# A change to a kernel

A Trainium2 kernel in raw Bass. Each change is traced through the code before it is run; then its result is given, and at the end why.

## The inputs

The reference program's inputs, by name, type and shape:

~~~text
x: float32 [64, 64, 288]
cond_1152: float32 [64, 288]
L0_cond_w_qkv: float32 [288, 864]
L0_cond_b_qkv: float32 [864]
L0_cond_w_proj: float32 [288, 288]
L0_cond_b_proj: float32 [288]
L0_cond_w_fc1: float32 [288, 1152]
L0_cond_b_fc1: float32 [1152]
L0_cond_w_fc2: float32 [1152, 288]
L0_cond_b_fc2: float32 [288]
L0_cond_w_ada: float32 [288, 1728]
L0_cond_b_ada: float32 [1728]
L1_cond_w_adaln: float32 [288, 1728]
L1_cond_b_adaln: float32 [1728]
L1_cond_w_qkv: float32 [288, 864]
L1_cond_b_qkv: float32 [864]
L1_cond_w_proj: float32 [288, 288]
L1_cond_b_proj: float32 [288]
L1_cond_w_gate: float32 [288, 4]
L1_cond_w1: float32 [4, 288, 1152]
L1_cond_b1: float32 [4, 1152]
L1_cond_w2: float32 [4, 1152, 288]
L1_cond_b2: float32 [4, 288]
~~~

## The kernel

This version passes the check below. Parts that the changes do not touch are left out, as marked.

~~~python
import concourse.bass as bass
from concourse import mybir
from contextlib import ExitStack
F32 = mybir.dt.float32
F32R = mybir.dt.float32r
ALU = mybir.AluOpType
ACT = mybir.ActivationFunctionType
AX = mybir.AxisListType
P = 128
NSEQ, SEQ, D = 64, 64, 288
HEADS = 16
HD = D // HEADS
HID = 4 * D
EXPERTS = 4
TILES = NSEQ * SEQ // P
BLK = 2 * P
NB = NSEQ * SEQ // BLK
MCH = HID // P
EPS = 1e-6
LAYERS = 2
PASSES_MLP = 1 + EXPERTS
# ... lines 22 to 28 stand in the diff
DEPTH = ST_GATE
def build(nc, x, cond, w_qkv, b_qkv, w_proj, b_proj, w_up, b_up, w_down, b_down, w_ada, b_ada,
          w_gate, out):
    ctx = ExitStack()
    with ctx:
        def sb(name, shape, dt=F32):
            return ctx.enter_context(nc.sbuf_tensor(name, shape, dt))
        def sem(name):
            return ctx.enter_context(nc.semaphore(name))
        X = sb("X", [P, TILES, D])
        HT = sb("HT", [P, 3, TILES * P])
        hs = [sb(f"hs{i}", [P, 5, BLK], F32R) for i in range(2)]
        ident = sb("ident", [P, P])
# ... lines 42 to 47 stand in the diff
        bqk = [sb(f"bqk{l}", [P, 6]) for l in range(LAYERS)]
        bv = sb("bv", [P, LAYERS, 3])
        bdown_bc = [sb(f"bdown_bc{i}", [P, D]) for i in range(2)]
        bup = [sb(f"bup{i}", [P, MCH]) for i in range(2)]
        logits = sb("logits", [P, TILES, EXPERTS])
        cw = sb("cw", [P, TILES, EXPERTS])
        wg = sb("wg", [P, 3, EXPERTS])
# ... lines 55 to 65 left out
            def take(self, name, shape, dt=F32):
                n = 4
                for k in shape[1:]:
                    n *= k
                t = nc.alloc_sbuf_tensor_at(name, shape, dt, offset=self.at)
                self.at += (n + 31) // 32 * 32
                assert self.at <= top, (name, self.at, top)
                return t
        ctx.enter_context(nc.sbuf_tensor("fence", [P, (top - base) // 4 - 64], F32))
# ... lines 75 to 82 left out
        w1 = [w1a, w1b]
        w1raw = [Region(at_w1b).take("w1a_raw", [P, 5, HID]), Region(base).take("w1b_raw", [P, 5, HID])]
        wrawC = r.take("wrawC", [P, HID])
# ... lines 86 to 93 stand in the diff
        r = Region(base)
        kbd = r.take("kbd", [P, HEADS, BLK])
        qT = [r.take(f"qT{i}", [P, 3, BLK]) for i in range(2)]
        assert r.at <= base + W1_BYTES
        r = Region(base + W1_BYTES)
# ... lines 99 to 105 stand in the diff
        u01 = r.take("u01", [P, 3, P])
# ... lines 107 to 128 stand in the diff
        gemm = [ctx.enter_context(nc.psum_tensor(f"gemm{i}", [P, 512], F32)) for i in range(2)]
# ... lines 130 to 150 stand in the diff
        ot_mm, ot_sb, os_hi, os_lo, pj_mm, y_bias, y_gate, x_attn = map(sem, (
            "ot_mm", "ot_sb", "os_hi", "os_lo", "pj_mm", "y_bias", "y_gate", "x_attn"))
        lg_mm, lg_sb = map(sem, ("lg_mm", "lg_sb"))
# ... lines 154 to 157 left out
        def seven(pe, dst, stationary, moving, w_first):
            for n, (ws, xs, rows) in enumerate(PAIRS):
                a, b = (ws, xs) if w_first else (xs, ws)
                mm = pe.matmul(dst, stationary(a, rows), moving(b, rows),
                               start=(n == 0), stop=(n == len(PAIRS) - 1))
            return mm
# ... lines 164 to 169 left out
        for ph in range(7):
# ... lines 171 to 183 left out
        SLICES = 3
        SPLIT = 2 * SLICES
        SCOLS = HID // SLICES
        def split_w1_hi(act, ph, c):
            w5, cs = w1[ph % 2], slice(c * SCOLS, (c + 1) * SCOLS)
            if c == 0:
                act.wait_ge(w1_in, W1_IN[ph + 1])
            act.activation(w5[:, 0:2, cs], w1raw[ph % 2][:, 2:4, cs], ACT.Copy).then_inc(w_hi, 1)
            act.activation(w5[0:3 * TAIL, 4, cs], wrawC[0:3 * TAIL, cs], ACT.Copy).then_inc(w_hi, 1)
        def split_w1_lo(dve, ph, c):
            w5, cs = w1[ph % 2], slice(c * SCOLS, (c + 1) * SCOLS)
            if c == 0:
                dve.wait_ge(w1_in, W1_IN[ph + 1])
            dve.wait_ge(w_hi, SPLIT * ph + 2 * c + 1)
            dve.tensor_tensor(w5[:, 2:4, cs], w1raw[ph % 2][:, 2:4, cs], w5[:, 0:2, cs].bitcast(F32),
                              ALU.subtract).then_inc(w_lo, 1)
            dve.wait_ge(w_hi, SPLIT * ph + 2 * c + 2)
            low = w5[2 * TAIL:3 * TAIL, 4, cs]
            dve.tensor_tensor(low, wrawC[2 * TAIL:3 * TAIL, cs], low.bitcast(F32), ALU.subtract).then_inc(w_lo, 1)
        def load_mlp_bias(sp, g):
            sp.dma_start(bup[g % 2][:, :], b_up[g].rearrange("(m p) -> p m", p=P),
# ... lines 205 to 232 stand in the diff
                pool.memset(head_mask[:, :], 1.0).then_inc(const_done, 1)
                pool.memset(bv[:, :, :], 0.0).then_inc(const_done, 1)
                pool.memset(mhalf[:, :], -0.5).then_inc(const_done, 1)
# ... lines 236 to 239 left out
                for h0, h1 in GROUPS:
# ... lines 241 to 245 left out
                    pool.affine_select(out=part, in_=part, compare_op=ALU.is_ge, fill=0.0,
                                       base=HD - 1, pattern=[[HD, h1 - h0]], channel_multiplier=-1).then_inc(const_done, 1)
                    n += 1
            @block.scalar
# ... lines 250 to 271 stand in the diff
                pe.wait_ge(silu_done, 1)
                for s, (c0, c1) in enumerate(((0, P), (P, 2 * P), (2 * P, D))):
                    mm = pe.transpose(scores[0:c1 - c0, s * NSEQ:(s + 1) * NSEQ], scond[:, c0:c1], ident[0:NSEQ, 0:NSEQ])
# ... lines 275 to 326 stand in the diff
            return ap.rearrange("p (s q k) -> p s q k", s=3, q=2)
        def seq_mod(l, v, b, t):
            return mods[l][:, v, :, bass.ds(4 * b + 2 * t, 2)].unsqueeze(3).to_broadcast([P, 3, 2, SEQ])
# ... lines 330 to 334 left out
        def attention(l):
# ... lines 336 to 341 left out
            def steps(eng, body, after={}):
                for s in range(DEPTH):
                    body(s // 2, s % 2, [0 <= s - k for k in range(nstage)])
                    if s in after:
                        after[s]()
                with eng.Fori(DEPTH // 2, NB // 2) as h:
                    for par in range(2):
                        body(h, par, [True] * nstage)
                for s in range(NB, NB + DEPTH):
                    body(s // 2, s % 2, [s - k < NB for k in range(nstage)])
                    if s in after:
                        after[s]()
            def blk(h, par, k):
                return 2 * h + (par - k), (par - k) % 2
# ... lines 356 to 364 left out
                        return
# ... lines 366 to 372 stand in the diff
                        for par in range(2):
# ... lines 374 to 381 left out
                def _(pool):
# ... lines 383 to 398 left out
                    def body(h, par, live):
# ... lines 400 to 416 left out
                        if live[ST_PROJ]:
                            b, _ = blk(h, par, ST_PROJ)
                            for t in range(2):
                                ts = slice(t * P, (t + 1) * P)
                                pool.wait_ge(os_hi, 4 * L + 4 * b + 2 * t + 2)
                                pool.tensor_tensor(os5[:, 2:4, ts], oT[t][:, 0:2, :],
                                                   os5[:, 0:2, ts].bitcast(F32), ALU.subtract).then_inc(os_lo, 1)
                                pool.wait_ge(os_lo, 4 * L + 4 * b + 2 * t + 1)
# ... lines 425 to 431 stand in the diff
                                pool.wait_ge(y_bias, 2 * L + 2 * b + t + 1)
                                pool.tensor_tensor(y[t][:, :], y[t][:, :], gate_bc[i][:, t, :], ALU.mult).then_inc(y_gate, 1)
                                pool.wait_ge(y_gate, 2 * L + 2 * b + t + 1)
                                pool.tensor_tensor(tile(b, t), tile(b, t), y[t][:, :], ALU.add).then_inc(x_attn, 1)
                        if live[ST_LN2]:
                            shift(1, blk(h, par, ST_LN2)[0])
# ... lines 438 to 443 stand in the diff
                            b, _ = blk(h, par, ST_PV)
# ... lines 445 to 450 left out
                        if live[ST_QK]:
                            b, i = blk(h, par, ST_QK)
                            ge(act, v_mm, 2 * L + 2 * (b - 2) + 2)
                            for t in range(2):
# ... lines 455 to 457 left out
                                act.activation(hs[i][0:3 * TAIL, 4, ts], u[0][t][0:3 * TAIL, 2, :], ACT.Copy).then_inc(h_hi, 1)
                        def exps(t):
                            b, _ = blk(h, par, ST_SCORE)
# ... lines 461 to 473 stand in the diff
                        if live[ST_PROJ]:
                            b, _ = blk(h, par, ST_PROJ)
# ... lines 476 to 481 left out
                        if live[ST_GATE]:
                            b, _ = blk(h, par, ST_GATE)
                            for t in range(2):
                                act.wait_ge(ln_v[1], 2 * L + 2 * b + t + 1)
                                act.activation(HT[:, :, bass.ds(b * BLK + t * P, P)], u[1][t][:, :, :], ACT.Copy).then_inc(ht_done, 1)
# ... lines 487 to 502 stand in the diff
                                vals = gemm[t][:, 0:D].rearrange("p (h o d) -> p h o d", o=2, d=HD)
                                for half in range(2):
                                    for odd in range(2):
                                        act.activation(
# ... lines 507 to 522 stand in the diff
                            rows = P if s < 2 else 3 * TAIL
                            dve.tensor_scalar(bvB[0:rows, s, :], onesr[0:rows, :], bv[0:rows, l, s:s + 1], None, ALU.mult).then_inc(bv_done, 1)
# ... lines 525 to 573 left out
                    def body(h, par, live):
# ... lines 575 to 589 left out
                        if live[ST_PV]:
                            b, _ = blk(h, par, ST_PV)
                            for t in range(2):
# ... lines 593 to 600 left out
                                dve.tensor_copy(o[t][:, D:XCOLS].rearrange("p (r c) -> p r c", r=REP - 1),
# ... lines 602 to 614 stand in the diff
                                dve.wait_ge(lg_mm, 2 * b + t + 1)
                                dve.tensor_copy(logits[:, bass.ds(2 * b + t, 1), :].rearrange("p o e -> p (o e)"),
# ... lines 617 to 625 left out
                        if live[ST_LN2]:
                            ln_scale(1, blk(h, par, ST_LN2)[0])
# ... lines 628 to 642 stand in the diff
                            mm = pe.matmul(tbank[0][:, 0:D], bvB[0:rows, s, :], w5[0:rows, ws, 3 * D:HID].bitcast(F32),
# ... lines 644 to 647 left out
                    def transposes(src, dst):
                        for s in range(3):
                            mm = pe.transpose(dst[:, s * P:(s + 1) * P], src[:, s * P:(s + 1) * P], ident[:, :])
                        return mm
                    def score(h, par, t):
# ... lines 653 to 660 stand in the diff
                                mm = pe.matmul(scores[half * SEQ:(half + 1) * SEQ, h0 * SEQ:h1 * SEQ],
                                               qT[i][0:M, g, js], kbd[0:M, h0:h1, js], start=True, stop=True)
# ... lines 663 to 673 left out
                    def body(h, par, live):
# ... lines 675 to 688 left out
                        if live[ST_PV]:
                            b, i = blk(h, par, ST_PV)
                            pe.wait_ge(v_sb, 8 * L + 8 * b + 8)
                            for t in range(2):
# ... lines 693 to 699 left out
                                mm.then_inc(pv_mm, 1)
# ... lines 701 to 714 stand in the diff
                                pe.wait_ge(ln_v[1], 2 * L + 2 * b + t + 1)
# ... lines 716 to 719 left out
                                mm.then_inc(lg_mm, 1)
# ... lines 721 to 727 stand in the diff
                        if live[ST_PROJ]:
                            b, _ = blk(h, par, ST_PROJ)
# ... lines 730 to 742 left out
                        if live[ST_LN2]:
                            b, _ = blk(h, par, ST_LN2)
                            for t in range(2):
# ... lines 746 to 752 stand in the diff
                for g in passes:
                    body(g, 0, 0)
                    body(g, 1, 1)
                    body(g, 2, 0)
                    with eng.Fori(2, NB // 2) as h:
                        body(g, 2 * h - 1, 1)
                        body(g, 2 * h, 0)
                    body(g, NB - 1, 1)
# ... lines 761 to 770 left out
            with nc.Block() as block:
# ... lines 772 to 807 left out
                def _(pool):
                    for g in passes:
                        N = NB * g
# ... lines 811 to 817 left out
                def _(act):
                    def split(g, b, i):
                        N = NB * g
                        ge(act, f1_mm, MCH * N + MCH * (b - 1))
                        cols = bass.ds(b * BLK, BLK)
# ... lines 823 to 828 stand in the diff
                            act.wait_ge(bias_in, 32 * (g + 1))
                            act.wait_ge(wdn_in, 16 * (g + 1))
                        for m in range(MCH):
                            n = MCH * NB * g + MCH * b + m
                            act.wait_ge(f1_mm, n + 1)
                            ge(act, g_lo, n - 2)
# ... lines 835 to 847 left out
                def _(dve):
                    def split(g, b, i):
                        N = NB * g
# ... lines 851 to 872 left out
                    def body(g, b, i):
                        first = isinstance(b, int) and b == 0
                        for m in range(MCH):
# ... lines 876 to 887 left out
                            if splits_next(g, b, m):
                                split_w1_lo(dve, phase_of_mlp(g) + 1, m // SLICES)
                            if m == 2:
                                if isinstance(b, int) and b == 1:
                                    dve.wait_ge(bias_in, 32 * (g + 1))
                                if before(g, b):
                                    evacuate(*before(g, b), 1 - i)
                            if m == 5 and behind(g, b):
                                split(*behind(g, b), 1 - i)
                    steps(dve, body)
                    evacuate(passes[-1], NB - 1, 1)
                @block.tensor
                def _(pe):
# ... lines 901 to 908 left out
                    def down(g, b, i, m):
                        N = NB * g
# ... lines 911 to 935 left out
        def routing(dve, m):
            def link(op):
# ... lines 938 to 964 stand in the diff
        mlp(list(range(1, PASSES_MLP)))
# ... lines 966 to 981 left out
    w1 = given("w1", L1_cond_w1)
# ... lines 983 to 1005 left out
~~~

## The check

Each version is built for the chip and then run in the instruction-level simulator with its race detector on. The run must end, and the outputs must be finite and agree with the reference within bounds. A version can fail by a data race, a semaphore race, a deadlock, NaN or inf, wrong values, a read of memory that it has not written, or a refusal by the build. The simulator fills memory that was never written with NaN and refuses most reads of bytes that still belong to an earlier tile. The race detector takes semaphore waits and drains, with what follows from them, as order. Queue order serves between TensorE's matmuls and transposes, except in the row-tile case below; on another engine it does not order a compute instruction's write after an earlier compute instruction's read, whatever the distance. It also counts as data races, when nothing orders them, two engines on one PSUM bank and 32-partition quadrant, reads included; two matmuls from different row tiles of one tiling mode into one bank and quadrant; and two Pool instructions in which different Q7 cores both read or both write the same 16 partitions, the cores being counted from each operand's start partition. A wait on an engine's compute instruction covers its earlier compute instructions. Most reads of SBUF or PSUM bytes last written under another tensor's name are refused, padding included.

## Change 1, to the kernel above

~~~diff
--- before.py
+++ after.py
@@ -22,7 +22,15 @@
 TAIL = D - 2 * P
 REP = P // TAIL
 XCOLS = 3 * P
-GROUPS = [(0, 6), (6, 11), (11, 16)]
+GROUPS = [(0, 7), (7, 14), (14, 16)]
+KEYS2 = 64
+M2 = KEYS2 + (GROUPS[2][1] - GROUPS[2][0]) * HD
+K_, Q_ = 1, 0
+QK_ITEMS = [[(K_, 0, 0)], [(K_, 1, 0)], [(Q_, 0, 0)], [(Q_, 1, 0)], [(K_, 2, KEYS2), (Q_, 2, 0)]]
+QK_SB = [0, 1, 2, 3, 4, 6]
+KBD_DVE = [(0, 7), (7, 8)]
+KBD_POOL = (8, 11)
+KBD_ACT = list(range(11, HEADS))
 PAIRS = [(0, 0, P), (1, 1, P), (0, 2, P), (1, 3, P), (2, 0, P), (3, 1, P), (4, 4, 3 * TAIL)]
 VW = HD + 1
 ST_LN1, ST_QK, ST_SCORE, ST_PV, ST_PROJ, ST_LN2, ST_GATE = range(7)
@@ -42,6 +50,7 @@
         mods = [sb(f"mods{l}", [P, 4, 3, NSEQ]) for l in range(LAYERS)]
         head_mask = sb("head_mask", [P, HEADS])
         mhalf = sb("mhalf", [P, 2])
+        warm = sb("warm", [P, 2])
         gate_bc = [sb(f"gate_bc{i}", [P, 2, D]) for i in range(2)]
         y = [sb(f"y{t}", [P, D]) for t in range(2)]
         bproj_bc = [sb(f"bproj_bc{l}", [P, D]) for l in range(LAYERS)]
@@ -86,8 +95,9 @@
         gel = [r.take(f"gel{i}", [P, BLK]) for i in range(3)]
         gelu_hi = [r.take(f"gelu_hi{i}", [P, BLK], F32R) for i in range(3)]
         gelu_lo = [r.take(f"gelu_lo{i}", [P, BLK], F32R) for i in range(3)]
-        rank = r.take("rank", [P, EXPERTS, TILES])
-        cmp = r.take("cmp", [P, TILES])
+        rank = r.take("rank", [P, TILES, EXPERTS])
+        cmp = r.take("cmp", [P, TILES, EXPERTS])
+        ncmp = r.take("ncmp", [P, TILES])
         lmax = r.take("lmax", [P, TILES])
         esel = r.take("esel", [P, TILES, EXPERTS])
         esum = r.take("esum", [P, TILES])
@@ -99,7 +109,7 @@
         kT = r.take("kT", [P, 3, BLK])
         vbd = [r.take(f"vbd{i}", [P, 4, HEADS // 2, 2 * VW]) for i in range(2)]
         os5 = r.take("os5", [P, 5, BLK], F32R)
-        u00 = r.take("u00", [P, 3, P])
+        wqk2 = r.take("wqk2", [P, 5, M2], F32R)
         assert r.at <= base + W1_BYTES + 2 * WDN_BYTES
         r = Region(base + W1_BYTES + 2 * WDN_BYTES)
         prob = [r.take(f"prob{t}", [P, HEADS, SEQ]) for t in range(2)]
@@ -107,22 +117,23 @@
         assert r.at <= at_w1b
         r = Region(at_rest)
         probT = [r.take(f"probT{t}", [P, 8 * P]) for t in range(2)]
-        u = [[u00, u01], [r.take(f"u1{t}", [P, 3, P]) for t in range(2)]]
+        u = [[r.take("u00", [P, 3, P]), u01], [r.take(f"u1{t}", [P, 3, P]) for t in range(2)]]
         o = [r.take(f"o{t}", [P, XCOLS]) for t in range(2)]
         oT = [r.take(f"oT{t}", [P, 3, P]) for t in range(2)]
         r = Region(r.at - 2 * 4 * 3 * P)
         bvB = r.take("bvB", [P, 3, P])
         onesr = r.take("onesr", [P, P])
         r = Region(base)
-        wada = [r.take(f"wada{l}", [P, 3, 6 * D]) for l in range(LAYERS)]
+        wada0 = r.take("wada0", [P, 3, 6 * D])
         cnd = r.take("cnd", [NSEQ, D])
         scond = r.take("scond", [NSEQ, D])
         scT = r.take("scT", [P, 3, NSEQ])
         assert r.at <= at_w1b
-        ada = [HT[0:NSEQ, 0, 6 * D * l:6 * D * (l + 1)] for l in range(LAYERS)]
-        adaC = [HT[0:NSEQ, 1, 4 * P * l:4 * P * (l + 1)].rearrange("b (v r c) -> b v r c", v=4, r=REP)
+        free = HT[:, :, :].rearrange("p s n -> p (s n)")
+        wada = [wada0, free[:, 0:3 * 6 * D].rearrange("p (s n) -> p s n", s=3)]
+        ada = [free[0:NSEQ, (18 + 6 * l) * D:(24 + 6 * l) * D] for l in range(LAYERS)]
+        adaC = [free[0:NSEQ, 30 * D + 4 * P * l:30 * D + 4 * P * (l + 1)].rearrange("b (v r c) -> b v r c", v=4, r=REP)
                 for l in range(LAYERS)]
-        bada = [HT[0:NSEQ, 2, 6 * D * l:6 * D * (l + 1)] for l in range(LAYERS)]
         gates_d = nc.dram_tensor("gates_d", (LAYERS, 2, NSEQ, D), F32).ap()
         scores = ctx.enter_context(nc.psum_tensor("scores", [P, 1024], F32))
         probT_ps = ctx.enter_context(nc.psum_tensor("probT_ps", [P, 1024], F32))
@@ -130,21 +141,22 @@
         tbank = [ctx.enter_context(nc.psum_tensor(f"tbank{i}", [P, 512], F32)) for i in range(2)]
         up_ps = [scores[:, 0:BLK], scores[:, 512:512 + BLK], probT_ps[:, 0:BLK]]
         down_ps = [[gemm[0], gemm[1]], [tbank[0], tbank[1]]]
-        x_first, x_rest, cond_in, small_in, gates_out = map(sem, (
-            "x_first", "x_rest", "cond_in", "small_in", "gates_out"))
+        x_first, x_rest, cond_in = map(sem, ("x_first", "x_rest", "cond_in"))
+        small_in = [sem(f"small_in{l}") for l in range(LAYERS)]
+        gates_out = [sem(f"gates_out{l}") for l in range(LAYERS)]
         wada_in = [sem(f"wada_in{l}") for l in range(LAYERS)]
         w1_in, wdn_in, bias_in, out_done = map(sem, ("w1_in", "wdn_in", "bias_in", "out_done"))
         gate_in = [sem(f"gate_in{i}") for i in range(2)]
         const_done, silu_done, silu_mm, silu_sb = map(sem, ("const_done", "silu_done", "silu_mm", "silu_sb"))
         ada_mm, ada_sb, adaC_sb, mods_mm, mods_sb = map(sem, ("ada_mm", "ada_sb", "adaC_sb", "mods_mm", "mods_sb"))
-        w_hi, w_lo, wd_hi, wd_lo, bv_done, bv_mm, bp_done, vbd_init = map(sem, (
-            "w_hi", "w_lo", "wd_hi", "wd_lo", "bv_done", "bv_mm", "bp_done", "vbd_init"))
+        w_hi, w_lo, wd_hi, wd_lo, w2_done, bv_done, bv_mm, bp_done, vbd_init = map(sem, (
+            "w_hi", "w_lo", "wd_hi", "wd_lo", "w2_done", "bv_done", "bv_mm", "bp_done", "vbd_init"))
         ln_stats, ln_mv, ln_ve, ln_rstd, ln_xn, ln_T, ln_u, ln_v = (
             [sem(f"{n}{k}") for k in range(2)] for n in (
                 "ln_stats", "ln_mv", "ln_ve", "ln_rstd", "ln_xn", "ln_T", "ln_u", "ln_v"))
         h_hi, h_lo, ht_done = map(sem, ("h_hi", "h_lo", "ht_done"))
-        qk_mm, qk_sb, v_mm, v_sb, kbd_done, kbd_act = map(sem, (
-            "qk_mm", "qk_sb", "v_mm", "v_sb", "kbd_done", "kbd_act"))
+        qk_mm, qk_sb, v_mm, v_sb, kbd_done, kbd_act, kbd_pool = map(sem, (
+            "qk_mm", "qk_sb", "v_mm", "v_sb", "kbd_done", "kbd_act", "kbd_pool"))
         s_mm, s_max, s_sub, s_exp = map(sem, ("s_mm", "s_max", "s_sub", "s_exp"))
         pt_mm, pt_sb, pv_mm, o_rec, o_norm, o_full = map(sem, (
             "pt_mm", "pt_sb", "pv_mm", "o_rec", "o_norm", "o_full"))
@@ -205,28 +217,72 @@
                          allow_slow_non_contiguous=True).then_inc(bias_in, 16)
             sp.dma_start(bdown_bc[g % 2][:, :], b_down[g].unsqueeze(0).to_broadcast([P, D])).then_inc(bias_in, 16)
         NADA = 6 * D // 4
-        ada_ps = [gemm[0], gemm[1], tbank[0], tbank[1]]
-        SMALL = 2 + LAYERS * (6 + 4 + 1)
+        ada_ps = [[gemm[0], gemm[1], tbank[0], tbank[1]],
+                  [probT_ps[:, 0:512], probT_ps[:, 512:1024], scores[:, 512:1024], scores[:, 0:512]]]
+        mods_ps = [gemm, tbank]
+        SMALL = 6 + 4 + 1
+        def load_ada(sp, l):
+            sp.dma_start(wada[l][:, 0:2, :], w_ada[l][0:2 * P, :].rearrange("(s p) n -> p s n", p=P)).then_inc(wada_in[l], 16)
+            sp.dma_start(wada[l][0:TAIL, 2, :], w_ada[l][2 * P:D, :]).then_inc(wada_in[l], 16)
+            sp.dma_start(ada[l], b_ada[l].unsqueeze(0).to_broadcast([NSEQ, 6 * D])).then_inc(wada_in[l], 16)
+        def load_x(sp, q, done):
+            sp.dma_start(X[:, 8 * q:8 * q + 8, :],
+                         x[1024 * q:1024 * q + 1024, :].rearrange("(t p) c -> p t c", p=P)).then_inc(done, 16)
+        def store_gates(sp, l):
+            sp.wait_ge(ada_sb, 4 * l + 4)
+            for q in range(2):
+                c0 = (2 + 3 * q) * D
+                sp.dma_start(gates_d[l, q], ada[l][:, c0:c0 + D]).then_inc(gates_out[l], 16)
+        def ada_product(pe, l, j):
+            if j == 0:
+                pe.wait_ge(wada_in[l], 48)
+            for k, rows in enumerate((P, P, TAIL)):
+                mm = pe.matmul(ada_ps[l][j][0:NSEQ, 0:NADA], scT[0:rows, k, :], wada[l][0:rows, k, j * NADA:(j + 1) * NADA],
+                               start=(k == 0), stop=(k == 2))
+            mm.then_inc(ada_mm, 1)
+        def ada_bias(dve, l, j):
+            cs = slice(j * NADA, (j + 1) * NADA)
+            if j == 0:
+                dve.wait_ge(wada_in[l], 48)
+            dve.wait_ge(ada_mm, 4 * l + j + 1)
+            dve.tensor_tensor(ada[l][:, cs], ada_ps[l][j][0:NSEQ, 0:NADA], ada[l][:, cs], ALU.add).then_inc(ada_sb, 1)
+        def repeat_tails(dve, l):
+            dve.wait_ge(ada_sb, 4 * l + 4)
+            for v, part in enumerate((0, 1, 3, 4)):
+                c0 = part * D + 2 * P
+                dve.tensor_copy(adaC[l][:, v, :, :], ada[l][:, c0:c0 + TAIL].unsqueeze(1).to_broadcast([NSEQ, REP, TAIL])).then_inc(adaC_sb, 1)
+        def mods_transposes(pe, l):
+            pe.wait_ge(ada_sb, 4 * l + 4)
+            pe.wait_ge(adaC_sb, 4 * l + 4)
+            for v, part in enumerate((0, 1, 3, 4)):
+                for s in range(3):
+                    c0 = (3 * (v % 2) + s) * NSEQ
+                    src = (ada[l][:, part * D + s * P:part * D + (s + 1) * P] if s < 2 else
+                           adaC[l][:, v, :, :].rearrange("b r c -> b (r c)"))
+                    mm = pe.transpose(mods_ps[l][v // 2][:, c0:c0 + NSEQ], src, ident[0:NSEQ, 0:NSEQ])
+                mm.then_inc(mods_mm, 1)
+        def mods_copy(dve, l):
+            for v in range(4):
+                dve.wait_ge(mods_mm, 4 * l + v // 2 * 2 + 2)
+                c0 = 3 * (v % 2) * NSEQ
+                src = mods_ps[l][v // 2][:, c0:c0 + 3 * NSEQ].rearrange("p (s b) -> p s b", s=3)
+                if v % 2:
+                    dve.tensor_scalar(mods[l][:, v, :, :], src, 1.0, None, ALU.add).then_inc(mods_sb, 1)
+                else:
+                    dve.tensor_copy(mods[l][:, v, :, :], src).then_inc(mods_sb, 1)
         with nc.Block() as block:
             @block.sync
             def _(sp):
                 sp.dma_start(cnd[:, :], cond).then_inc(cond_in, 16)
-                for l in range(LAYERS):
-                    sp.dma_start(wada[l][:, 0:2, :], w_ada[l][0:2 * P, :].rearrange("(s p) n -> p s n", p=P)).then_inc(wada_in[l], 16)
-                    sp.dma_start(wada[l][0:TAIL, 2, :], w_ada[l][2 * P:D, :]).then_inc(wada_in[l], 16)
-                    sp.dma_start(bada[l], b_ada[l].unsqueeze(0).to_broadcast([NSEQ, 6 * D])).then_inc(wada_in[l], 16)
+                load_ada(sp, 0)
+                load_ada(sp, 1)
                 load_w1(sp, 0)
                 load_w1C(sp, 0)
-                for q in range(4):
-                    sp.dma_start(X[:, 8 * q:8 * q + 8, :],
-                                 x[1024 * q:1024 * q + 1024, :].rearrange("(t p) c -> p t c", p=P)).then_inc(x_rest if q else x_first, 16)
+                load_x(sp, 0, x_first)
+                for q in range(1, 4):
+                    load_x(sp, q, x_rest)
                 for l in range(LAYERS):
-                    sp.wait_ge(ada_sb, 4 * l + 4)
-                    for q in range(2):
-                        c0 = (2 + 3 * q) * D
-                        sp.dma_start(gates_d[l, q], ada[l][:, c0:c0 + D]).then_inc(gates_out, 16)
-                sp.wait_ge(small_in, 16 * SMALL)
-                sp.wait_ge(bias_in, 64)
+                    store_gates(sp, l)
             @block.gpsimd
             def _(pool):
                 pool.memset(ident[:, :], 0.0).then_inc(const_done, 1)
@@ -250,22 +306,23 @@
             def _(act):
                 act.wait_ge(cond_in, 16)
                 act.activation(scond[:, :], cnd[:, :], ACT.Silu).then_inc(silu_done, 1)
+                for c in range(SLICES):
+                    split_w1_hi(act, 0, c)
                 act.wait_ge(const_done, 4)
-                act.dma_start(wg[:, 0:2, :], w_gate[0:2 * P, :].rearrange("(s p) n -> p s n", p=P)).then_inc(small_in, 16)
-                act.dma_start(wg[0:TAIL, 2, :], w_gate[2 * P:D, :]).then_inc(small_in, 16)
                 for l in range(LAYERS):
                     for g, (h0, h1) in enumerate(GROUPS):
                         for q in range(2):
-                            act.dma_start(bqk[l][0:(h1 - h0) * HD, 3 * (1 - q) + g:3 * (1 - q) + g + 1],
-                                           b_qkv[l][q * D + h0 * HD:q * D + h1 * HD].unsqueeze(1)).then_inc(small_in, 16)
+                            p0 = KEYS2 if q == K_ and g == 2 else 0
+                            act.dma_start(bqk[l][p0:p0 + (h1 - h0) * HD, 3 * q + g:3 * q + g + 1],
+                                           b_qkv[l][q * D + h0 * HD:q * D + h1 * HD].unsqueeze(1)).then_inc(small_in[l], 16)
                     for s, p0, rows in ((0, 0, P), (1, 0, P), (2, 0, TAIL), (2, 2 * TAIL, TAIL)):
                         c0 = 2 * D + s * P
-                        act.dma_start(bv[p0:p0 + rows, l, s:s + 1], b_qkv[l][c0:c0 + rows].unsqueeze(1)).then_inc(small_in, 16)
-                    act.dma_start(bproj_bc[l][:, :], b_proj[l].unsqueeze(0).to_broadcast([P, D])).then_inc(small_in, 16)
+                        act.dma_start(bv[p0:p0 + rows, l, s:s + 1], b_qkv[l][c0:c0 + rows].unsqueeze(1)).then_inc(small_in[l], 16)
+                    act.dma_start(bproj_bc[l][:, :], b_proj[l].unsqueeze(0).to_broadcast([P, D])).then_inc(small_in[l], 16)
+                act.dma_start(wg[:, 0:2, :], w_gate[0:2 * P, :].rearrange("(s p) n -> p s n", p=P)).then_inc(small_in[1], 16)
+                act.dma_start(wg[0:TAIL, 2, :], w_gate[2 * P:D, :]).then_inc(small_in[1], 16)
                 load_mlp_bias(act, 0)
                 load_mlp_bias(act, 1)
-                for c in range(SLICES):
-                    split_w1_hi(act, 0, c)
             @block.tensor
             def _(pe):
                 pe.wait_ge(const_done, 11)
@@ -275,52 +332,33 @@
                 mm.then_inc(silu_mm, 1)
                 pe.wait_ge(silu_sb, 1)
                 for l in range(LAYERS):
-                    pe.wait_ge(wada_in[l], 48)
                     for j in range(4):
-                        if l:
-                            pe.wait_ge(ada_sb, j + 1)
-                        for k, rows in enumerate((P, P, TAIL)):
-                            mm = pe.matmul(ada_ps[j][0:NSEQ, 0:NADA], scT[0:rows, k, :], wada[l][0:rows, k, j * NADA:(j + 1) * NADA],
-                                           start=(k == 0), stop=(k == 2))
-                        mm.then_inc(ada_mm, 1)
-                    pe.wait_ge(adaC_sb, 4 * l + 4)
-                    for v, part in enumerate((0, 1, 3, 4)):
-                        if l and v % 2 == 0:
-                            pe.wait_ge(mods_sb, 2 + v)
-                        for s in range(3):
-                            c0 = (v // 2) * 512 + (3 * (v % 2) + s) * NSEQ
-                            src = (ada[l][:, part * D + s * P:part * D + (s + 1) * P] if s < 2 else
-                                   adaC[l][:, v, :, :].rearrange("b r c -> b (r c)"))
-                            mm = pe.transpose(scores[:, c0:c0 + NSEQ], src, ident[0:NSEQ, 0:NSEQ])
-                        mm.then_inc(mods_mm, 1)
+                        ada_product(pe, l, j)
+                for l in range(LAYERS):
+                    mods_transposes(pe, l)
             @block.vector
             def _(dve):
                 dve.wait_ge(silu_mm, 1)
                 dve.tensor_copy(scT[:, 0:2, :], scores[:, 0:2 * NSEQ].rearrange("p (s b) -> p s b", s=2))
                 dve.tensor_copy(scT[0:TAIL, 2, :], scores[0:TAIL, 2 * NSEQ:3 * NSEQ]).then_inc(silu_sb, 1)
                 for l in range(LAYERS):
-                    dve.wait_ge(wada_in[l], 48)
                     for j in range(4):
-                        cs = slice(j * NADA, (j + 1) * NADA)
-                        dve.wait_ge(ada_mm, 4 * l + j + 1)
-                        dve.tensor_tensor(ada[l][:, cs], ada_ps[j][0:NSEQ, 0:NADA], bada[l][:, cs], ALU.add).then_inc(ada_sb, 1)
-                    dve.wait_ge(ada_sb, 4 * l + 4)
-                    for v, part in enumerate((0, 1, 3, 4)):
-                        c0 = part * D + 2 * P
-                        dve.tensor_copy(adaC[l][:, v, :, :], ada[l][:, c0:c0 + TAIL].unsqueeze(1).to_broadcast([NSEQ, REP, TAIL])).then_inc(adaC_sb, 1)
-                    for v in range(4):
-                        dve.wait_ge(mods_mm, 4 * l + v // 2 * 2 + 2)
-                        c0 = (v // 2) * 512 + 3 * (v % 2) * NSEQ
-                        src = scores[:, c0:c0 + 3 * NSEQ].rearrange("p (s b) -> p s b", s=3)
-                        if v % 2:
-                            dve.tensor_scalar(mods[l][:, v, :, :], src, 1.0, None, ALU.add).then_inc(mods_sb, 1)
-                        else:
-                            dve.tensor_copy(mods[l][:, v, :, :], src).then_inc(mods_sb, 1)
+                        ada_bias(dve, l, j)
+                    repeat_tails(dve, l)
+                for l in range(LAYERS):
+                    mods_copy(dve, l)
                 for c in range(SLICES):
                     split_w1_lo(dve, 0, c)
         def ge(eng, s, value):
             if not isinstance(value, int) or value > 0:
                 eng.wait_ge(s, value)
+        def group_of(head):
+            return next(g for g, (h0, h1) in enumerate(GROUPS) if h0 <= head < h1)
+        def mask_heads(eng, h0, h1):
+            g = group_of(h0)
+            M, nh = (GROUPS[g][1] - GROUPS[g][0]) * HD, h1 - h0
+            return eng.tensor_tensor(kbd[0:M, h0:h1, :], kT[0:M, g, :].unsqueeze(1).to_broadcast([M, nh, BLK]),
+                                     head_mask[0:M, h0:h1].unsqueeze(2).to_broadcast([M, nh, BLK]), ALU.mult)
         def tile(b, t):
             return X[:, bass.ds(2 * b + t, 1), :].rearrange("p o c -> p (o c)")
         def slots(ap):
@@ -366,7 +404,7 @@
             with nc.Block() as block:
                 @block.sync
                 def _(sp):
-                    sp.wait_ge(gates_out, 32 * LAYERS)
+                    sp.wait_ge(gates_out[l], 32)
                     gate_load(sp, l, 0, 0, 0)
                     gate_load(sp, l, 0, 1, 1)
                     with sp.Fori(1, NB // 2) as h:
@@ -425,7 +463,13 @@
                                 pool.tensor_tensor(os5[TAIL:2 * TAIL, 4, ts], oT[t][TAIL:2 * TAIL, 2, :],
                                                    os5[TAIL:2 * TAIL, 4, ts].bitcast(F32), ALU.subtract).then_inc(os_lo, 1)
                                 pool.wait_ge(os_lo, 4 * L + 4 * b + 2 * t + 2)
-                            g, i = blk(h, par, ST_PROJ)
+                        if live[ST_QK]:
+                            b, _ = blk(h, par, ST_QK)
+                            pool.wait_ge(qk_sb, 6 * L + 6 * b + QK_SB[2])
+                            ge(pool, s_mm, 2 * L + 2 * (b - 1) + 2)
+                            mask_heads(pool, *KBD_POOL).then_inc(kbd_pool, 1)
+                        if live[ST_PROJ]:
+                            b, i = blk(h, par, ST_PROJ)
                             for t in range(2):
                                 if t == 0:
                                     pool.wait_ge(gate_in[i], 256 * ph + 32 * (h + (par - ST_PROJ) // 2) + 32)
@@ -438,6 +482,12 @@
                     steps(pool, body)
                 @block.scalar
                 def _(act):
+                    act.activation(warm[:, 0:1], mhalf[:, 0:1], ACT.Exp)
+                    c0 = GROUPS[2][0] * HD
+                    for slots_, rows in ((slice(0, 4), P), (slice(4, 5), 3 * TAIL)):
+                        act.activation(wqk2[0:rows, slots_, 0:KEYS2], w1[0][0:rows, slots_, c0:c0 + KEYS2].bitcast(F32), ACT.Copy).then_inc(w2_done, 1)
+                        act.activation(wqk2[0:rows, slots_, KEYS2:M2], w1[0][0:rows, slots_, D + c0:2 * D].bitcast(F32), ACT.Copy).then_inc(w2_done, 1)
+                    act.wait_ge(small_in[l], 16 * SMALL + 32 * l)
                     act.wait_ge(vbd_init, 6 * (l + 1))
                     def body(h, par, live):
                         if live[ST_PV]:
@@ -461,13 +511,15 @@
                             act.wait_ge(s_sub, 2 * L + 2 * b + t + 1)
                             act.activation(prob[t][:, :, :], prob[t][:, :, :], ACT.Exp, scale=float(HD) ** -0.5).then_inc(s_exp, 1)
                         def mask_keys(b, first, end):
-                            h0, h1 = GROUPS[2]
-                            M = (h1 - h0) * HD
                             if first == 0:
                                 ge(act, s_mm, 2 * L + 2 * (b - 1) + 2)
-                                act.wait_ge(qk_sb, 6 * L + 6 * b + 3)
-                            for n in range(h0 + first, h0 + end):
-                                act.activation(kbd[0:M, n, :], kT[0:M, 2, :], ACT.Copy,
+                                act.wait_ge(qk_sb, 6 * L + 6 * b + QK_SB[2])
+                            if first == 3:
+                                act.wait_ge(qk_sb, 6 * L + 6 * b + QK_SB[5])
+                            for n in KBD_ACT[first:end]:
+                                g = group_of(n)
+                                M = (GROUPS[g][1] - GROUPS[g][0]) * HD
+                                act.activation(kbd[0:M, n, :], kT[0:M, g, :], ACT.Copy,
                                                scale=head_mask[0:M, n:n + 1]).then_inc(kbd_act, 1)
                         if live[ST_SCORE]:
                             exps(0)
@@ -487,16 +539,18 @@
                         if live[ST_QK]:
                             b, i = blk(h, par, ST_QK)
                             ge(act, s_mm, 2 * L + 2 * (b - 2) + 2)
-                            for n in range(6):
-                                g = n % 3
-                                M = (GROUPS[g][1] - GROUPS[g][0]) * HD
+                            ge(act, kbd_pool, L + b)
+                            for n, item in enumerate(QK_ITEMS):
+                                act.wait_ge(qk_mm, 5 * L + 5 * b + n + 1)
                                 if n < 2:
-                                    ge(act, kbd_done, 2 * L + 2 * (b - 1) + g + 1)
-                                act.wait_ge(qk_mm, 6 * L + 6 * b + n + 1)
-                                dst = qT[i][0:M, g, :] if n >= 3 else kT[0:M, g, :]
-                                act.activation(dst, gemm[n % 2][0:M, 0:BLK], ACT.Identity, bias=bqk[l][0:M, n:n + 1]).then_inc(qk_sb, 1)
-                                if n >= 3:
-                                    mask_keys(b, n - 3, n - 2)
+                                    ge(act, kbd_done, 2 * L + 2 * (b - 1) + n + 1)
+                                for q, g, p0 in item:
+                                    M = (GROUPS[g][1] - GROUPS[g][0]) * HD
+                                    dst = (qT[i] if q == Q_ else kT)[0:M, g, :]
+                                    act.activation(dst, gemm[(n + 1) % 2][p0:p0 + M, 0:BLK], ACT.Identity,
+                                                   bias=bqk[l][p0:p0 + M, 3 * q + g:3 * q + g + 1]).then_inc(qk_sb, 1)
+                                if n in (2, 3):
+                                    mask_keys(b, n - 2, n - 1)
                             ge(act, pv_mm, 2 * L + 2 * (b - 2) + 2)
                             for t in range(2):
                                 act.wait_ge(v_mm, 2 * L + 2 * b + t + 1)
@@ -507,16 +561,22 @@
                                             vbd[i][odd * SEQ:(odd + 1) * SEQ, 2 * t + half, :, odd * VW:odd * VW + HD],
                                             vals[half * SEQ:(half + 1) * SEQ, :, odd, :], ACT.Copy).then_inc(v_sb, 1)
                         if live[ST_QK]:
-                            mask_keys(b, 3, 5)
+                            mask_keys(b, 2, 3)
+                            mask_keys(b, 3, len(KBD_ACT))
                         if live[ST_SCORE]:
                             exps(1)
                     def next_weights():
                         for c in range(SLICES):
                             split_w1_hi(act, ph + 1, c)
-                    steps(act, body, {NB + ST_PROJ - 1: next_weights})
+                    def ada_out_of_HT():
+                        if l == 0:
+                            act.wait_ge(gates_out[0], 32)
+                            act.wait_ge(gates_out[1], 32)
+                    steps(act, body, {DEPTH - 1: ada_out_of_HT, NB + ST_PROJ - 1: next_weights})
                 @block.vector
                 def _(dve):
                     def value_bias():
+                        dve.wait_ge(small_in[l], 16 * SMALL + 32 * l)
                         dve.memset(onesr[:, :], 1.0).then_inc(bv_done, 1)
                         dve.wait_ge(bv_done, 4 * l + 1)
                         for s in range(3):
@@ -602,13 +662,10 @@
                                                 o[t][:, 2 * P:D].unsqueeze(1).to_broadcast([P, REP - 1, TAIL])).then_inc(o_full, 1)
                         if live[ST_QK]:
                             b, _ = blk(h, par, ST_QK)
-                            for g, (h0, h1) in enumerate(GROUPS[:2]):
-                                M, nh = (h1 - h0) * HD, h1 - h0
-                                dve.wait_ge(qk_sb, 6 * L + 6 * b + g + 1)
+                            for g, (h0, h1) in enumerate(KBD_DVE):
+                                dve.wait_ge(qk_sb, 6 * L + 6 * b + QK_SB[g + 1])
                                 ge(dve, s_mm, 2 * L + 2 * (b - 1) + 2)
-                                dve.tensor_tensor(kbd[0:M, h0:h1, :], kT[0:M, g, :].unsqueeze(1).to_broadcast([M, nh, BLK]),
-                                                  head_mask[0:M, h0:h1].unsqueeze(2).to_broadcast([M, nh, BLK]),
-                                                  ALU.mult).then_inc(kbd_done, 1)
+                                mask_heads(dve, h0, h1).then_inc(kbd_done, 1)
                         if l and live[ST_GATE]:
                             b, _ = blk(h, par, ST_GATE)
                             for t in range(2):
@@ -628,15 +685,19 @@
                     def rest_of_x():
                         if l == 0:
                             dve.wait_ge(x_rest, 48)
-                    def next_weights():
-                        for c in range(SLICES):
-                            split_w1_lo(dve, ph + 1, c)
+                    def next_weights(c):
+                        return lambda: split_w1_lo(dve, ph + 1, c)
                     if l == 0:
                         dve.wait_ge(x_first, 16)
-                    steps(dve, body, {0: value_bias, 1: proj_bias, 3: rest_of_x, NB + ST_PROJ - 1: next_weights})
+                    value_bias()
+                    after = {1: proj_bias, 3: rest_of_x}
+                    for c in range(SLICES):
+                        after[NB + ST_PROJ - 1 + c] = next_weights(c)
+                    steps(dve, body, after)
                 @block.tensor
                 def _(pe):
                     w5 = w1[0]
+                    pe.wait_ge(w2_done, 4 * (l + 1))
                     def proj_bias():
                         pe.wait_ge(bv_done, 4 * l + 4)
                         for n, (s, ws, rows) in enumerate(((0, 0, P), (0, 2, P), (1, 1, P), (1, 3, P), (2, 4, 3 * TAIL))):
@@ -653,8 +714,9 @@
                         b, i = blk(h, par, ST_SCORE)
                         ge(pe, s_sub, 2 * L + 2 * b + t)
                         pe.wait_ge(kbd_done, 2 * L + 2 * b + 2)
-                        pe.wait_ge(kbd_act, 5 * L + 5 * b + 5)
-                        for g, h0, h1 in ((0, 0, 6), (1, 6, 8), (1, 8, 11), (2, 11, 16)):
+                        pe.wait_ge(kbd_act, len(KBD_ACT) * (L + b + 1))
+                        pe.wait_ge(kbd_pool, L + b + 1)
+                        for g, h0, h1 in ((0, 0, 7), (1, 7, 8), (1, 8, 14), (2, 14, 16)):
                             M = (GROUPS[g][1] - GROUPS[g][0]) * HD
                             for half in range(2):
                                 js = slice((2 * t + half) * SEQ, (2 * t + half + 1) * SEQ)
@@ -701,14 +763,19 @@
                         if live[ST_QK]:
                             b, i = blk(h, par, ST_QK)
                             pe.wait_ge(h_lo, 4 * L + 4 * b + 4)
-                            for n in range(6):
-                                h0, h1 = GROUPS[n % 3]
-                                M = (h1 - h0) * HD
-                                c0 = (1 - n // 3) * D + h0 * HD
+                            for n, item in enumerate(QK_ITEMS):
                                 if n >= 2:
-                                    pe.wait_ge(qk_sb, 6 * L + 6 * b + n - 1)
-                                seven(pe, gemm[n % 2][0:M, 0:BLK], lambda s, r: w5[0:r, s, c0:c0 + M],
-                                      lambda s, r: hs[i][0:r, s, :], True).then_inc(qk_mm, 1)
+                                    pe.wait_ge(qk_sb, 6 * L + 6 * b + QK_SB[n - 1])
+                                q, g, _ = item[0]
+                                h0, h1 = GROUPS[g]
+                                M, c0 = (h1 - h0) * HD, q * D + h0 * HD
+                                if len(item) == 1:
+                                    mm = seven(pe, gemm[(n + 1) % 2][0:M, 0:BLK], lambda s, r: w5[0:r, s, c0:c0 + M],
+                                               lambda s, r: hs[i][0:r, s, :], True)
+                                else:
+                                    mm = seven(pe, gemm[(n + 1) % 2][0:M2, 0:BLK], lambda s, r: wqk2[0:r, s, :],
+                                               lambda s, r: hs[i][0:r, s, :], True)
+                                mm.then_inc(qk_mm, 1)
                         if l and live[ST_GATE]:
                             b, _ = blk(h, par, ST_GATE)
                             for t in range(2):
@@ -721,7 +788,7 @@
                         if live[ST_QK]:
                             b, i = blk(h, par, ST_QK)
                             for t in range(2):
-                                pe.wait_ge(qk_sb, 6 * L + 6 * b + 4 + t + 1)
+                                pe.wait_ge(qk_sb, 6 * L + 6 * b + QK_SB[4 + t])
                                 ts = slice(t * P, (t + 1) * P)
                                 seven(pe, gemm[t][:, 0:D], lambda s, r: hs[i][0:r, s, ts],
                                       lambda s, r: w5[0:r, s, 2 * D:3 * D], False).then_inc(v_mm, 1)
@@ -746,7 +813,7 @@
                                 pe.wait_ge(ln_xn[1], 4 * L + 4 * b + 2 * t + 2)
                                 tbank_free(pe, h, par, live, LN2, t)
                                 transposes(u[1][t][:, :, :].rearrange("p s k -> p (s k)"), tbank[t]).then_inc(ln_T[1], 1)
-                    steps(pe, body, {1: proj_bias, 2: proj_bias_read})
+                    steps(pe, body, {0: proj_bias, 2: proj_bias_read})
         def mlp(passes):
             l = min(passes[0], 1)
             def steps(eng, body):
@@ -823,6 +890,7 @@
                         act.activation(hs[i][:, 0:2, :], HT[:, 0:2, cols], ACT.Copy).then_inc(m_hi, 1)
                         act.activation(hs[i][0:3 * TAIL, 4, :], HT[0:3 * TAIL, 2, cols], ACT.Copy).then_inc(m_hi, 1)
                     split(passes[0], 0, 0)
+                    act.activation(warm[:, 1:2], mhalf[:, 1:2], ACT.Gelu_apprx_tanh)
                     def body(g, b, i):
                         first = isinstance(b, int) and b == 0
                         if first:
@@ -938,27 +1006,28 @@
                 op.then_inc(route_step, 1)
                 route_steps[0] += 1
                 dve.wait_ge(route_step, route_steps[0])
-            lg = [logits[:, :, e] for e in range(EXPERTS)]
             if m == 0:
                 link(dve.tensor_reduce(out=lmax[:, :], in_=logits[:, :, :], axis=AX.X, op=ALU.max))
                 dve.tensor_tensor(esel[:, :, :], logits[:, :, :], lmax[:, :].unsqueeze(2).to_broadcast([P, TILES, EXPERTS]),
                                   ALU.subtract).then_inc(route, 1)
                 link(dve.memset(rank[:, :, :], 0.0))
-            elif m <= EXPERTS:
-                e = m - 1
-                for j in range(EXPERTS):
-                    if j != e:
-                        link(dve.tensor_tensor(cmp[:, :], lg[j], lg[e], ALU.is_ge if j < e else ALU.is_gt))
-                        link(dve.tensor_tensor(rank[:, e, :], rank[:, e, :], cmp[:, :], ALU.add))
-            elif m in (6, 7):
+            elif m < EXPERTS:
+                j = m - 1
+                n = EXPERTS - 1 - j
+                wins = cmp[:, :, 0:n]
+                link(dve.tensor_tensor(wins, logits[:, :, j:j + 1].to_broadcast([P, TILES, n]), logits[:, :, j + 1:EXPERTS], ALU.is_ge))
+                link(dve.tensor_tensor(rank[:, :, j + 1:EXPERTS], rank[:, :, j + 1:EXPERTS], wins, ALU.add))
+                link(dve.tensor_reduce(out=ncmp[:, :], in_=wins, axis=AX.X, op=ALU.add))
+                link(dve.tensor_tensor(rank[:, :, j], rank[:, :, j], ncmp[:, :], ALU.subtract))
+            elif m in (5, 6):
                 dve.wait_ge(route_e, 1)
-                for e in (2 * (m - 6), 2 * (m - 6) + 1):
-                    link(dve.tensor_scalar(cmp[:, :], rank[:, e, :], 2.0, None, ALU.is_lt))
-                    link(dve.tensor_tensor(esel[:, :, e], esel[:, :, e], cmp[:, :], ALU.mult))
+                for e in (2 * (m - 5), 2 * (m - 5) + 1):
+                    link(dve.tensor_scalar(ncmp[:, :], rank[:, :, e], 2.0 - (EXPERTS - 1 - e), None, ALU.is_lt))
+                    link(dve.tensor_tensor(esel[:, :, e], esel[:, :, e], ncmp[:, :], ALU.mult))
             elif m == 8:
                 link(dve.tensor_reduce(out=esum[:, :], in_=esel[:, :, :], axis=AX.X, op=ALU.add))
-                link(dve.reciprocal(cmp[:, :], esum[:, :]))
-                link(dve.tensor_tensor(cw[:, :, :], esel[:, :, :], cmp[:, :].unsqueeze(2).to_broadcast([P, TILES, EXPERTS]), ALU.mult))
+                link(dve.reciprocal(lmax[:, :], esum[:, :]))
+                link(dve.tensor_tensor(cw[:, :, :], esel[:, :, :], lmax[:, :].unsqueeze(2).to_broadcast([P, TILES, EXPERTS]), ALU.mult))
         attention(0)
         mlp([0])
         attention(1)
~~~

### Trace

1. Hunks in order.
- Constants: GROUPS becomes 7/7/2 heads; new KEYS2=64, M2=100, QK_ITEMS, QK_SB; masking is shared by DVE, Pool and Act.
- `warm` is added; `rank`, `cmp`, `ncmp` are reshaped.
- `wqk2` takes the place of `u00`, which moves to the rest region.
- `wada[1]`, `ada`, `adaC` move into HT; `bada` goes.
- `small_in` and `gates_out` are split per layer; `w2_done` and `kbd_pool` are new.
- Setup: helper functions, new PSUM banks, Act's split moved ahead of its DMAs; sync loses its waits on `small_in` and `bias_in`.
- Attention: `gates_out[l]`, Pool mask, `wqk2` copies, five QK items, `ada_out_of_HT`, `value_bias` earlier, DVE split spread over steps, PE `proj_bias` after step 0.
- MLP: a warm-up Gelu. Routing: pairwise wins.

2. QK shapes. HD=18, so groups 0 and 1 have 126 rows and group 2 has 36. c0=252. `wqk2` columns 0:64 take w1 columns 252:316 (36 query columns and 28 unused), and columns 64:100 take 540:576. The output rows 0:36 are Q, 64:100 are K. The bias DMA uses p0=64 and column 3*1+2=5, and Act reads `bqk[l][64:100, 5:6]`. Shapes and writers agree.

3. QK counts. Items use gemm 1,0,1,0,1. After them `qk_sb` stands at 1,2,3,4,6. Item 2 waits 1 (gemm1 free), item 3 waits 2, item 4 waits 3. V at t=0 waits 4 (item 3, gemm0), at t=1 waits 6 (item 4, gemm1). `qk_mm` rises by 5 per block, matching `5 * L + 5 * b + n + 1`. The banks are handed over correctly.

4. Can Act overwrite kT while block b-1 is still being masked? Items 0 and 1 wait on `kbd_done`; `ge(act, kbd_pool, L + b)` covers Pool. Act's own reads of heads 11..15 need an order too. `exps(0)` comes earlier in the step and waits on `s_sub`, which follows the score, and score waits `kbd_act` at 5*(L+b+1) for that block. Closed. Heads 14 and 15 wait for `QK_SB[5]`=6, which covers kT group 2.

5. Pool's mask: heads 8..10, partitions from 0, SBUF only, legal. It waits `qk_sb` 2 and `s_mm` for block b-1. The preceding Pool write starting at partition 32 is followed by a wait on `os_lo`. PE needs `kbd_pool` only for the score of the next step, and the proj inputs `os_lo` come before the mask, so no cycle shows.

6. Scores: heads 0-6, 7, 8-13, 14-15. Head 7 ends at column 512, so no matmul crosses a bank. K=36 starts at partition 0 as the others do, so no second row tile appears.

7. HT as scratch: 12288 floats per partition. `wada[1]` is 0:5184, `ada` 5184:8640, `adaC` 8640:9664. Bounds hold, and ranges are disjoint. `ada` is filled by the third DMA of `wada_in[l]`, and DVE waits 48. HT is first written at step 6, by GATE; `ada_out_of_HT` runs after step DEPTH-1=5 and waits both `gates_out` at 32. Two stores of 16 each make 32, so that wait is full.

8. Setup PSUM: layer 1 products use `probT_ps` and `scores`; the scores read of scT precedes `silu_sb`, on which PE waits. Mods transposes into gemm and tbank wait `ada_sb` at 4 or 8, after DVE's reads. Act's early split writes `w1[0]`; wada0 lies below `at_w1b` by the assert, and attention reads `w1[0]` while kbd sits at `base`, so `w1[0]` is not there. The layout lines are left out.

9. Space: kT 3072, vbd 9728, os5 5120, wqk2 2016 come to 19936 bytes against an unprinted 2*WDN_BYTES. The rest region grows by 1536 bytes; its limit `top` is unprinted. No total can be formed.

10. `proj_bias` after step 0: tbank[0] is written, DVE uses it after step 1, PE's follow-up is after step 2. Step 1 has LN1 and QK live, kinds already live in step 2 inside the earlier window. Nothing printed shows a tbank write there. `value_bias` runs before the steps, so PE's wait on `bv_done` can be met.

11. Routing: for j=0, n=3, wins are added to ranks 1..3 and subtracted from rank 0. Stored rank of e is the true one minus (3-e); the comparison is with 2-(3-e). Ties use is_ge for the lower index, as before. `lmax` is reused after linked waits. Values agree.

12. Removed waits. `small_in` is replaced: layer 0 has 6+4+1=11 DMAs, waited at 176; layer 1 has 13, waited at 16*11+32=208. Both are full totals for their own semaphore.

13. `sp.wait_ge(bias_in, 64)` is also removed, and `bias_in` is not split. `load_mlp_bias(act, 0)` issues two DMAs of 16, and `load_mlp_bias(act, 1)` two more, back to back with no wait between. What now stands between these and the consumers? MLP pass 0 has `act.wait_ge(bias_in, 32 * (g + 1))` =32, and DVE the same. All four increments, total 64, may be in flight on one semaphore. A value of 32 can come from one DMA of g=0 and one of g=1, or from partial engine completions.

14. Does issue order on Act's queue close it? The Trainium skill's page on DMA says completion is not FIFO per issuing engine and that two DMAs in flight sharing one semaphore can satisfy the wait early. The Act wait on `small_in` names another semaphore and says nothing of these DMAs. A block's end does not show as covering DMAs: the old sync code waited for 64 explicitly. The sync lines of attention and MLP are partly left out, but the printed ones hold no wait for 64 before pass 0. So the wait at 32 can be met by different increments, and `bup[0]` and `bdown_bc[0]` are then not known to be filled.

15. Weighing: the QK regrouping, HT scratch and routing close on their lines. The one open fault is `bias_in`: on every schedule the wait for 32 has four candidate increments of 16. The race detector should report this as a semaphore race; a data race on `bup` is its consequence. The forecast is a semaphore race at the first MLP pass.

Verdict before the run: it fails with a semaphore race (chance of passing: 17 in 100).

### Result

The version failed with a semaphore race.

~~~text
SemaphoreRace: Activation (I-4324) waits for semaphore $111 bias_in >= 32, which can be met by Activation (I-181) (incremented it to 16), Activation (I-182) (incremented it to 32) and also by Activation (I-183) (incremented it to 48), Activation (I-184) (incremented it to 64): on hardware the wait may pass after either.
~~~

## Trying a fix

Step 13 found this: Activation's wait I-4324 for `bias_in >= 32` counts I-181 and I-182, while I-183 and I-184 (48, 64) are unordered against it. A full wait for 64 is needed before `mlp([0])`; `ada_out_of_HT` keeps it out of setup and covers DVE's wait too.

~~~diff
--- before.py
+++ after.py
@@ -573,4 +573,5 @@
                             act.wait_ge(gates_out[0], 32)
                             act.wait_ge(gates_out[1], 32)
+                            act.wait_ge(bias_in, 64)
                     steps(act, body, {DEPTH - 1: ada_out_of_HT, NB + ST_PROJ - 1: next_weights})
                 @block.vector
~~~

Four increments of 16 give exactly 64, so Activation passes in attention 0 only after all four DMAs. The block's end then orders them before both engines' waits for 32, as it did for the removed sync wait. All four are issued in setup, so no new deadlock shows. The remaining risk is a second fault in attention 1 or the routing, hidden so far; their printed counts close. Chance of passing: 82 in 100.

The patched version passed the check.

The run confirms that a wait for 64 on Act in attention 0 satisfies the check at both later waits for 32; no chip ran it. The patch cures the fault and keeps setup free of the wait. Act also waits there for the g=1 loads, which pass 0 does not use. "A full wait for 64 is needed" is too strong: one semaphore for each parity of `g`, with matching waits, would also serve.

## Why change 1 failed

The deciding rule is the one that the Trainium skill's DMA page gives: completion is not FIFO per issuing engine, and two DMAs in flight on one semaphore can satisfy a wait early. An increment that a wait does not count is safe when it is ordered after the wait, or after the increments that the wait counted. Before the change, `sp.wait_ge(bias_in, 64)` in the setup block put all four increments issued in setup ahead of the later waits.

On a chip the order is equally missing, so `bup[0]` or `bdown_bc[0]` could be read before it has landed. With a whole attention layer between, a stale read is unlikely in practice (not run).

The trace in hindsight. The forecast was right, and by the real cause. Steps 13 and 14 decided it, and they hold. Step 1 is wrong in two details that do not bear on the outcome: `ada` and `adaC` already lay in HT and only move within it, and `ncmp` is new, not reshaped. Step 3's count is right: item 4 waits for `QK_SB[3]`, which is 3. That is enough, since `qk_sb` at 3 means that Act has read item 2 out of gemm1, so the handover of the banks stands. Steps 8, 9, 10 and 14 rested partly on left-out lines: the place of `w1[0]`, the space limit, the `tbank` use, and the unprinted sync code. The patched version keeps this diff's other hunks, so the check found nothing wrong there; that settles those doubts for the check only. The data race that step 15 named as a consequence was not reported, and the patched version does not have it.

To carry over. When a change deletes a wait for the full total of a DMA semaphore, list every later wait for a smaller value on that semaphore and check whether increments of other DMAs still in flight can meet it.
